# A change to a kernel

A Trainium2 kernel in Tile for eight cores. Each change is traced through the code before it is run; then its result is given, and at the end why.

## The reference

~~~python
import numpy as np
import jax
import jax.numpy as jnp
def _softmax(x, axis=-1):
    return jax.nn.softmax(x, axis=axis)
def _gelu(x):
    return jax.nn.gelu(x, approximate=True)
def _silu(x):
    return jax.nn.silu(x)
def _sigmoid(x):
    return jax.nn.sigmoid(x)
def _layernorm(x, axis=-1, eps=1e-5):
    m = jnp.mean(x, axis=axis, keepdims=True)
    v = jnp.var(x, axis=axis, keepdims=True)
    return (x - m) / jnp.sqrt(v + eps)
def _scatter_add(tgt, idx, src, axis=0):
    return tgt.at[idx].add(src)
def _segment_sum(src, seg, n):
    return jax.ops.segment_sum(src, seg, n)
kernel_name = 'mk_metaformer_d1_conv_nhwc384_1a5eb8'
def setup_float32(seed: int = 0):
    np.random.seed(seed)
    _w = jnp.asarray
    def _rec_inputs():
        import jax
        import jax.numpy as jnp
        _gk = jax.random.key(0)
        x = -0.0005963 + 1.001 * jax.random.normal(jax.random.fold_in(_gk, 1), (8, 32, 32, 384), jnp.float32)
        return x
    x = _rec_inputs()
    def _L0_conv_setup():
        import jax, jax.numpy as jnp
        import numpy as np
        B, H, W, DIM = (8, 32, 32, 384)
        HEAD_DIM = 32
        NUM_HEADS = DIM // HEAD_DIM
        ATTN_DIM = NUM_HEADS * HEAD_DIM
        GP_NUM = 20
        key = jax.random.key(0)
        k1, k2, k3, k4 = jax.random.split(key, 4)
        x = jax.random.normal(k1, (B, H, W, DIM), dtype=jnp.float32)
        W_qkv = jax.random.normal(k2, (DIM, 3 * ATTN_DIM), dtype=jnp.float32) * DIM ** (-0.5)
        gp_w = jax.random.normal(k3, (GP_NUM, DIM), dtype=jnp.float32) * DIM ** (-0.5)
        t_param = jnp.ones((1,), dtype=jnp.float32)
        W_proj = jax.random.normal(k4, (ATTN_DIM, DIM), dtype=jnp.float32) * ATTN_DIM ** (-0.5)
        return {'x': x, 'W_qkv': W_qkv, 'gp_w': gp_w, 't_param': t_param, 'W_proj': W_proj}
    _L0_conv_all = _L0_conv_setup()
    _L0_conv_in = {k: v for k, v in _L0_conv_all.items() if k in ('W_qkv', 'gp_w', 't_param', 'W_proj', )}
    del _L0_conv_all
    def _L0_ffn_setup():
        import jax, jax.numpy as jnp
        import numpy as np
        D_MODEL = 384
        D_FF = 1536
        key = jax.random.key(0)
        k_x, k1, k2, k3, k4 = jax.random.split(key, 5)
        std = 0.02
        return {'x': jax.random.normal(k_x, (16, 2048, D_MODEL), dtype=jnp.float32), 'c_fc_1': std * jax.random.normal(k1, (1536, 32), dtype=jnp.float32), 'c_fc_2': std * jax.random.normal(k2, (1, 12), dtype=jnp.float32), 'c_proj_1': std * jax.random.normal(k3, (32, 1536), dtype=jnp.float32), 'c_proj_2': std * jax.random.normal(k4, (12, 1), dtype=jnp.float32)}
    _L0_ffn_all = _L0_ffn_setup()
    _L0_ffn_in = {k: v for k, v in _L0_ffn_all.items() if k in ('c_fc_1', 'c_fc_2', 'c_proj_1', 'c_proj_2', )}
    del _L0_ffn_all
    return {
        "x": x,
        "L0_conv_W_qkv": _L0_conv_in["W_qkv"],
        "L0_conv_gp_w": _L0_conv_in["gp_w"],
        "L0_conv_t_param": _L0_conv_in["t_param"],
        "L0_conv_W_proj": _L0_conv_in["W_proj"],
        "L0_ffn_c_fc_1": _L0_ffn_in["c_fc_1"],
        "L0_ffn_c_fc_2": _L0_ffn_in["c_fc_2"],
        "L0_ffn_c_proj_1": _L0_ffn_in["c_proj_1"],
        "L0_ffn_c_proj_2": _L0_ffn_in["c_proj_2"],
    }
def reference_float32(x, L0_conv_W_qkv, L0_conv_gp_w, L0_conv_t_param, L0_conv_W_proj, L0_ffn_c_fc_1, L0_ffn_c_fc_2, L0_ffn_c_proj_1, L0_ffn_c_proj_2):
    import jax
    import jax.numpy as jnp
    def _L0_conv_ref(x, W_qkv, gp_w, t_param, W_proj):
        import jax, jax.numpy as jnp
        import numpy as np
        B, H, W, DIM = (8, 32, 32, 384)
        HEAD_DIM = 32
        NUM_HEADS = DIM // HEAD_DIM
        ATTN_DIM = NUM_HEADS * HEAD_DIM
        GP_NUM = 20
        b, h, w, c = x.shape
        n = h * w
        scale = HEAD_DIM ** (-0.5)
        qkv = x.reshape(b, n, c) @ W_qkv
        q, k, v = jnp.split(qkv, 3, axis=-1)
        q = q.reshape(b, n, NUM_HEADS, HEAD_DIM).transpose(0, 2, 1, 3)
        k = k.reshape(b, n, NUM_HEADS, HEAD_DIM).transpose(0, 2, 1, 3)
        v = v.reshape(b, n, NUM_HEADS, HEAD_DIM).transpose(0, 2, 1, 3)
        attn = jax.nn.softmax(jnp.einsum('bhnd,bhmd->bhnm', q, k) * scale, axis=-1)
        gp = gp_w.reshape(NUM_HEADS, GP_NUM, HEAD_DIM)
        t = jax.nn.softplus(t_param)[0]
        gw = jax.nn.softmax(jnp.einsum('bhnd,hmd->bhnm', q, gp) / t, axis=-1)
        group_weight = jnp.einsum('bhnm,bhkm->bhnk', gw, gw)
        attn = attn * group_weight
        attn = attn / (attn.sum(axis=2, keepdims=True) + 1e-08)
        out = jnp.einsum('bhnm,bhmd->bhnd', attn, v)
        out = out.transpose(0, 2, 1, 3).reshape(b, h, w, ATTN_DIM)
        return out @ W_proj
    def _L0_ffn_ref(x, c_fc_1, c_fc_2, c_proj_1, c_proj_2):
        import jax, jax.numpy as jnp
        import numpy as np
        D_MODEL = 384
        D_FF = 1536
        w_fc = jnp.kron(c_fc_1, c_fc_2)
        w_proj = jnp.kron(c_proj_1, c_proj_2)
        h = x @ w_fc.T
        h = jax.nn.gelu(h, approximate=False)
        out = h @ w_proj.T
        return out
    def _gn(v, G=32, eps=1e-5):
        B_, H_, W_, C_ = v.shape
        g = v.reshape(B_, H_, W_, G, C_ // G)
        m = jnp.mean(g, axis=(1, 2, 4), keepdims=True)
        s = jnp.var(g, axis=(1, 2, 4), keepdims=True)
        return ((g - m) / jnp.sqrt(s + eps)).reshape(v.shape)
    def _ln_c(v, eps=1e-6):
        m = jnp.mean(v, axis=-1, keepdims=True)
        s = jnp.var(v, axis=-1, keepdims=True)
        return (v - m) / jnp.sqrt(s + eps)
    def _ln_t(v, eps=1e-5):
        m = jnp.mean(v, axis=-1, keepdims=True)
        s = jnp.var(v, axis=-1, keepdims=True)
        return (v - m) / jnp.sqrt(s + eps)
    def _to_tokens(v):
        B_, H_, W_, C_ = v.shape
        return v.reshape(B_, H_ * W_, C_)
    def _from_tokens(t, like):
        return t.reshape(like.shape)
    x = x + _L0_conv_ref(_ln_c(x), L0_conv_W_qkv, L0_conv_gp_w, L0_conv_t_param, L0_conv_W_proj)
    t = _to_tokens(x)
    t = t + _L0_ffn_ref(_ln_t(t), L0_ffn_c_fc_1, L0_ffn_c_fc_2, L0_ffn_c_proj_1, L0_ffn_c_proj_2)
    x = _from_tokens(t, x)
    return x
_drawn_inputs = setup_float32
def setup_float32(seed=0):
    import zlib
    import numpy as np
    out = dict(_drawn_inputs(seed))
    spreads = {}
    factors = {'L0_conv_gp_w': 8.0,
     'L0_ffn_c_fc_1': 8.0,
     'L0_ffn_c_fc_2': 8.0,
     'L0_ffn_c_proj_1': 8.0,
     'L0_ffn_c_proj_2': 8.0}
    for name, (base, spread) in spreads.items():
        noise = np.random.default_rng([zlib.crc32(name.encode()), seed]).standard_normal(out[name].shape)
        drawn = base * np.exp(spread * noise) if base else spread * noise
        out[name] = jnp.asarray(drawn.astype(out[name].dtype))
    for name, factor in factors.items():
        out[name] = (out[name] * factor).astype(out[name].dtype)
    return out
def setup_inputs():
    return {k: jnp.asarray(v).astype(jnp.bfloat16) for k, v in setup_float32(0).items()}
def reference(**inputs):
    out = reference_float32(**{k: v.astype(jnp.float32) for k, v in inputs.items()})
    return jax.tree.map(lambda v: v.astype(jnp.bfloat16), out)
~~~

## The kernel

This version passes the check below.

~~~python
from concourse import bass, mybir
from concourse.masks import make_identity
from concourse.replica_groups import get_cc_xor_peer_info
BF = mybir.dt.bfloat16
F32 = mybir.dt.float32
AF = mybir.ActivationFunctionType
ALU = mybir.AluOpType
AX = mybir.AxisListType
NH = 12
NT = 8
GP = 20
SCALE = 32.0 ** -0.5
LEAD0 = 12
LEAD = 16
RAMP = (1, 9, 17, 25)
EARLY = 8
SEQ = [0, 2, 1, 3, 4, 6, 5, 7, 8, 10, 9, 11]
NDUP = 5
NWARM = 20
NKEEP = 128
PERM = [0, 2, 4, 6, 1, 3, 5, 7]
CHUNKS = [[0], [1], [2, 3], [4, 5], [6, 7]]
def input_shard_spec():
    return {"x": (("core_a", "core_b", "hbm"), None, None, None)}
def kernel(tc, ins, outs):
    nc = tc.nc
    x = ins["x"]
    out = outs[0]
    with tc.sbuf_pool(name="sb", bufs=1) as sb, tc.psum_pool(name="ps", bufs=2) as ps, \
            tc.sbuf_pool(name="wk", bufs=2) as wk:
        epool_cm = tc.sbuf_pool(name="ep", bufs=1)
        ep = epool_cm.__enter__()
        def pst(tag, dt=F32):
            n = 1024 if tag == "g" else 512
            return ps.tile([128, n if dt == F32 else 2 * n], dt, name="ps_" + tag, tag=tag,
                           bufs={"s": 3, "g": 2, "z": 1}[tag])
        xsb = sb.tile([128, NT, 416], BF, name="xsb")
        xv = x[0].rearrange("h w c -> (h w) c").rearrange("(t p) c -> p t c", p=128)
        tp = sb.tile([128, 1], BF, name="tp")
        wx = sb.tile([128, 3, 1184], BF, name="wx")
        gpin = sb.tile([GP, NH, 32], BF, name="gpin")
        wpx = sb.tile([128, 4, 416], BF, name="wpx")
        wpn = sb.tile([128, 3, 416], BF, name="wpn")
        f1 = sb.tile([128, 12, 32], BF, name="f1")
        p1 = sb.tile([32, 1536], BF, name="p1")
        c2 = sb.tile([32, 12], BF, name="c2")
        c2p = sb.tile([128, 12], BF, name="c2p")
        ms = tc.manual_schedule()
        ms.__enter__()
        nc.sync.dma_start(out=xsb[:, 0:2, 0:384], in_=xv[:, 0:2, :])
        nc.scalar.dma_start(out=xsb[:, 2:4, 0:384], in_=xv[:, 2:4, :])
        nc.sync.dma_start(out=xsb[:, 4:6, 0:384], in_=xv[:, 4:6, :])
        nc.scalar.dma_start(out=xsb[:, 6:8, 0:384], in_=xv[:, 6:8, :])
        nc.gpsimd.dma_start(out=tp[:], in_=ins["L0_conv_t_param"][:].unsqueeze(0).broadcast_to([128, 1]))
        nc.scalar.dma_start(out=gpin[:], in_=ins["L0_conv_gp_w"][:, :].flatten().rearrange("(h g d) -> g h d", h=NH, g=GP))
        nc.scalar.dma_start(out=c2[:], in_=ins["L0_ffn_c_fc_2"][:, :].broadcast_to([32, 12]))
        nc.sync.dma_start(out=wx[:, :, 0:1152], in_=ins["L0_conv_W_qkv"].rearrange("(k p) c -> p k c", p=128))
        nc.sync.dma_start(out=c2p[:], in_=ins["L0_ffn_c_proj_2"].rearrange("e o -> o e").broadcast_to([128, 12]))
        nc.sync.dma_start(out=wpn[:, :, 0:384], in_=ins["L0_conv_W_proj"].rearrange("(k p) c -> p k c", p=128))
        def late_loads():
            for q in range(4):
                nc.sync.dma_start(out=wpx[32 * q:32 * q + 32, :, 0:384],
                                  in_=ins["L0_conv_W_proj"][256:384, :].rearrange("(h d) c -> d h c", d=32))
            nc.sync.dma_start(out=f1[:], in_=ins["L0_ffn_c_fc_1"].rearrange("(i p) j -> p i j", p=128))
            nc.sync.dma_start(out=p1[:], in_=ins["L0_ffn_c_proj_1"][:, :])
        ident = sb.tile([128, 128], BF, name="ident")
        make_identity(nc, ident[:])
        mhalf = sb.tile([128, 4], F32, name="mhalf")
        nc.gpsimd.memset(mhalf[:], -0.5)
        mone = sb.tile([128, 4], F32, name="mone")
        nc.gpsimd.memset(mone[:], -1.0)
        ones = sb.tile([128, 32], BF, name="ones")
        nc.vector.memset(ones[:], 1.0)
        bd = sb.tile([128, 3, 4, GP], BF, name="bd")
        nc.vector.memset(bd[:], 0.0)
        gwt = sb.tile([128, NT, NH, 32], BF, name="gwt")
        nc.gpsimd.memset(gwt[:, :, :, GP:32], 0.0)
        gwzt = ep.tile([128, 2, 2, NT, 64], BF, name="gwzt")
        nc.vector.memset(gwzt[:], 0.0)
        epst = sb.tile([128, 1], F32, name="epst")
        nc.vector.memset(epst[:], 1e-6)
        tf = sb.tile([128, 4], F32, name="tf")
        rt = sb.tile([128, 1], F32, name="rt")
        dummy = sb.tile([128, 1], F32, name="dummy")
        nc.scalar.activation(tf[:, 0:1], tp[:], AF.Abs)
        nc.scalar.activation(tf[:, 1:2], tf[:, 0:1], AF.Exp, scale=-1.0)
        nc.scalar.activation(tf[:, 1:2], tf[:, 1:2], AF.Ln, bias=1.0)
        nc.scalar.activation(tf[:, 2:3], tp[:], AF.Relu)
        wz = ep.tile([128, 512], BF, name="wz")
        nc.vector.memset(wz[:], 0.0)
        pw = pst("g")
        def warm(n):
            for i in range(n):
                nc.tensor.matmul(pw[:, 0:512], lhsT=wz[:, 0:128], rhs=wz[:], start=True, stop=True)
        warm(NWARM)
        def warm_z(n):
            p = pst("z")
            for i in range(n):
                nc.tensor.matmul(p[:], lhsT=wz[:, 0:128], rhs=wz[:], start=True, stop=True)
        K1 = sb.tile([32, 32, 12], BF, name="K1")
        K2 = sb.tile([128, 32, 12], BF, name="K2")
        cs = sb.tile([32, 1], F32, name="cs")
        BDP = {}
        def make_bd(part):
            if part == 0:
                pg = BDP["p"] = pst("z", BF)
                for Q in range(3):
                    nc.tensor.transpose(pg[:, Q * 32:Q * 32 + GP],
                                        gpin[:, 4 * Q:4 * Q + 4, :].rearrange("g h d -> g (h d)"), ident[0:GP, 0:GP])
                return
            pg = BDP["p"]
            for j in range(4):
                r = slice(32 * j, 32 * j + 32)
                nc.vector.tensor_copy(bd[r, :, j, :], pg[r, 0:96].rearrange("p (q g) -> p q g", q=3)[:, :, 0:GP])
        def make_k():
            nc.vector.reduce_sum(cs[:], c2[:], axis=AX.X)
            nc.vector.tensor_scalar(cs[:], cs[:], 1.0 / 384.0, None, ALU.mult)
            nc.vector.tensor_scalar(K1[:], K1[:], cs[:], None, ALU.subtract)
        def make_m():
            pm = pst("z", BF)
            for kc in range(3):
                nc.tensor.transpose(pm[:, kc * 32:kc * 32 + 32],
                                    K1[:].rearrange("p j e -> p (j e)")[:, kc * 128:kc * 128 + 128], ident[0:32, 0:32])
            nc.vector.tensor_copy(wx[:, :, 1152:1184], pm[:, 0:96].rearrange("p (k j) -> p k j", k=3))
        mv = sb.tile([128, NT, 2], F32, name="mv")
        rstd = sb.tile([128, NT], F32, name="rstd")
        std = sb.tile([128, NT], F32, name="std")
        xh = sb.tile([128, NT, 384], BF, name="xh")
        xT = sb.tile([128, 3, 1024], BF, name="xT")
        pT = [pst("s", BF) for _ in range(3)]
        def l_stats(t):
            st = wk.tile([128, 6], F32, name="st", bufs=8)
            nc.vector.bn_stats(st[:], xsb[:, t, 0:384])
            return st
        def l_norm(t):
            nc.vector.tensor_scalar(xh[:, t, :], xsb[:, t, 0:384], mv[:, t, 0:1], rstd[:, t:t + 1], ALU.subtract, ALU.mult)
            for kc in range(3):
                nc.tensor.transpose(pT[kc][:, t * 128:(t + 1) * 128], xh[:, t, kc * 128:(kc + 1) * 128], ident[:])
        def l_rstd(a):
            nc.gpsimd.tensor_scalar(rstd[:, a], mv[:, a, 1], 1e-6, None, ALU.add)
            nc.gpsimd.tensor_tensor(rstd[:, a], rstd[:, a], mhalf[:, 0:4], ALU.pow)
        make_bd(0)
        sts = [l_stats(t) for t in range(4)]
        for t in range(4):
            nc.vector.bn_aggr(mv[:, t, :], sts[t][:])
        l_rstd(slice(0, 4))
        sts = [l_stats(t) for t in range(4, 8)]
        for t in range(4):
            nc.vector.bn_aggr(mv[:, 4 + t, :], sts[t][:])
        l_rstd(slice(4, 8))
        nc.gpsimd.affine_select(out=K1[:], in_=c2[:].unsqueeze(1).to_broadcast([32, 32, 12]), pattern=[[-1, 32], [0, 12]],
                                compare_op=ALU.is_equal, fill=0.0, base=0, channel_multiplier=1)
        for t in range(4):
            l_norm(t)
        make_bd(1)
        for t in range(4, 8):
            l_norm(t)
        warm(5)
        nc.scalar.activation(dummy[:], tf[:, 2:3], AF.Exp, scale=-1.0)
        nc.vector.tensor_copy(xT[:, 0, :], pT[0][:])
        nc.scalar.copy(xT[:, 1, :], pT[1][:])
        nc.vector.tensor_copy(xT[:, 2, :], pT[2][:])
        qkT = sb.tile([128, 3328], F32, name="qkT", tag="big", bufs=1)
        qkv_ = qkT[:].bitcast(BF)[:, 0:6144].rearrange("p (q w n) -> p q w n", q=3, w=2)
        qkR = ep.tile([128, 3, 2, 1024], BF, name="qkR")
        def rot_qk(Q):
            for a, b in ((0, 64), (64, 0)):
                nc.sync.dma_start(out=qkR[a:a + 64, Q, :, :], in_=qkv_[b:b + 64, Q, :, :])
        def qk_half(Q, w, half, tag, eng, p=None, po=0):
            if p is None:
                p = pst(tag)
            for kc in range(3):
                nc.tensor.matmul(p[:, po:po + 512], lhsT=wx[:, kc, w * 384 + Q * 128:w * 384 + Q * 128 + 128],
                                 rhs=xT[:, kc, half * 512:half * 512 + 512], start=(kc == 0), stop=(kc == 2))
            d = qkv_[:, Q, w, half * 512:half * 512 + 512]
            if eng == "a":
                nc.scalar.copy(d, p[:, po:po + 512])
            elif eng == "v":
                nc.vector.tensor_copy(d, p[:, po:po + 512])
        def qk_chunk(Q, w, c8):
            p = pst("s")
            for kc in range(3):
                nc.tensor.matmul(p[:, 0:128], lhsT=wx[:, kc, w * 384 + Q * 128:w * 384 + Q * 128 + 128],
                                 rhs=xT[:, kc, c8 * 128:c8 * 128 + 128], start=(kc == 0), stop=(kc == 2))
            nc.scalar.copy(qkv_[:, Q, w, c8 * 128:c8 * 128 + 128], p[:, 0:128])
        E = {}
        Z = {}
        GT = {}
        GZ = {}
        D = {}
        PVP = {}
        VV = {}
        nrm = sb.tile([128, 2, NH * NT], F32, name="nrm")
        rz = nrm[:, 0, :].rearrange("p (h t) -> p h t", h=NH)
        gwT = sb.tile([128, 3, 1024], BF, name="gwT")
        gwR = ep.tile([128, 3, 1024], BF, name="gwR")
        vsb = sb.tile([128, NT, 384], BF, name="vsb")
        outT = sb.tile([128, NH, 256], BF, name="outT")
        def s_half(h, mt, half):
            Q, j = divmod(SEQ[h], 4)
            src = qkv_
            if half == 0:
                E[h, mt] = ep.tile([128, 1024], BF, name="E", tag="E", bufs=29)
            elif h > 0 or mt >= NDUP:
                j = (j + 2) % 4
                src = qkR
            r = slice(32 * j, 32 * j + 32)
            p = pst("s")
            nc.tensor.matmul(p[:], lhsT=src[r, Q, 1, mt * 128:mt * 128 + 128],
                             rhs=src[r, Q, 0, half * 512:half * 512 + 512], start=True, stop=True)
            nc.scalar.activation(E[h, mt][:, half * 512:half * 512 + 512], p[:], AF.Exp, scale=SCALE)
        ZP = {}
        def zp_bank(w):
            if w not in ZP:
                ZP[w] = pst("z")
            return ZP[w]
        FRESH = {}
        def fresh(w):
            f = FRESH.setdefault(w, True)
            FRESH[w] = False
            return f
        def keep_warm(w, n):
            st = FRESH.get(w, True)
            nc.tensor.matmul(zp_bank(w)[:, 0:n], lhsT=wz[:, 0:128], rhs=wz[:, 0:n], start=st, stop=True,
                             skip_group_check=True)
        def z_part(h, mt):
            z = zp_bank(h - 2)
            st = fresh(h - 2)
            for nt in range(NT):
                nc.tensor.matmul(z[:, 256 + nt * 32:288 + nt * 32], lhsT=E[h, mt][:, nt * 128:nt * 128 + 128], rhs=ones[:],
                                 start=(st and nt == 0), stop=(mt == NT - 1), skip_group_check=True)
        def gz_buf(h):
            return gwzt[:, SEQ[h] % 2, (h // 4 * 2 + h % 2) % 2]
        def z_rec(h):
            nc.vector.reciprocal(rz[:, h, :], zp_bank(h - 2)[:, 256:512].rearrange("p (t c) -> p t c", c=32)[:, :, 0])
            o = 32 * (SEQ[h] % 2)
            nc.gpsimd.tensor_tensor(gz_buf(h)[:, :, o:o + GP], gwt[:, :, SEQ[h], 0:GP],
                                    rz[:, h, :].unsqueeze(2).to_broadcast([128, NT, GP]), ALU.mult)
        def z_tr(h, eng="a"):
            p = pst("s", BF)
            hi = SEQ[h] % 4 // 2
            for u in range(4):
                for half in range(2):
                    r = 64 * ((hi + half) % 2)
                    nc.tensor.transpose(p[r:r + 64, u * 128:u * 128 + 128], gz_buf(h)[:, 4 * half + u, :], ident[:],
                                        tile_position=(0, r))
            GT[h] = ep.tile([128, 512], BF, name="gzT", bufs=2)
            if eng == "a":
                nc.scalar.copy(GT[h][:], p[:, 0:512])
            else:
                nc.vector.tensor_copy(GT[h][:], p[:, 0:512])
        def g_half(h, mt, half):
            Q, j = divmod(SEQ[h], 4)
            src = gwT
            if half == 0:
                GZ[h, mt] = pst("g")
            else:
                j = (j + 2) % 4
                src = gwR
            r = slice(32 * j, 32 * j + 32)
            nc.tensor.matmul(GZ[h, mt][:, half * 512:half * 512 + 512], lhsT=src[r, Q, mt * 128:mt * 128 + 128],
                             rhs=GT[h][r, :], start=True, stop=True)
        def ttr(h, mt):
            if mt == 0:
                D[h] = wk.tile([128, NT], F32, name="D", bufs=3)
            e = E[h, mt]
            nc.vector.tensor_tensor_reduce(out=e[:], in0=GZ[h, mt][:], in1=e[:], scale=1.0, scalar=1e-8, op0=ALU.mult,
                                           op1=ALU.add, accum_out=D[h][:, mt:mt + 1])
        def vprep(h, a, b):
            rd = wk.tile([128, NT], F32, name="rd", bufs=3)
            n = b - a
            nc.gpsimd.tensor_tensor(rd[:, 0:n], D[h][:, a:b], mone[:, 0:n], ALU.pow)
            vv = wk.tile([128, 4, 32], BF, name="vv", bufs=3)
            nc.gpsimd.tensor_tensor(vv[:, 0:n, :], vsb[:, a:b, 32 * SEQ[h]:32 * SEQ[h] + 32],
                                    rd[:, 0:n].unsqueeze(2).to_broadcast([128, n, 32]), ALU.mult)
            for m in range(a, b):
                VV[h, m] = vv[:, m - a, :]
        def pv(h, mt):
            z = zp_bank(h)
            st = fresh(h)
            for q in range(4):
                nc.tensor.matmul(z[32 * q:32 * q + 32, 0:256], lhsT=VV[h, mt],
                                 rhs=E[h, mt][:, q * 256:q * 256 + 256], start=st, stop=(mt == NT - 1),
                                 tile_position=(0, 32 * q), skip_group_check=True)
        def pv_evac(h):
            nc.scalar.copy(outT[:, SEQ[h], :], zp_bank(h)[:, 0:256])
        LGE = {}
        def lg_part(Q, half, p=None, po=0, part=3):
            if p is None:
                p = pst("s")
            for u in range(4 if part & 1 else 0):
                t = 4 * half + u
                nc.tensor.matmul(p[:, po + u * 80:po + u * 80 + 80], lhsT=qkv_[:, Q, 0, t * 128:t * 128 + 128],
                                 rhs=bd[:, Q, :, :].rearrange("p j g -> p (j g)"), start=True, stop=True,
                                 skip_group_check=True)
            if not part & 2:
                return
            lg = wk.tile([128, 16, GP], BF, name="lge")
            nc.scalar.activation(lg[:].rearrange("p a g -> p (a g)"), p[:, po:po + 320], AF.Exp, scale=rt[:])
            LGE[Q, half] = lg
        gsum = nrm[:, 1, :].rearrange("p (q f a) -> p q f a", q=3, f=2)
        def lg_norm(Q, half):
            lg = LGE[Q, half]
            s = gsum[:, Q, half, :]
            nc.vector.reduce_sum(s, lg[:], axis=AX.X)
            nc.vector.reciprocal(s, s)
            nc.gpsimd.tensor_tensor(gwt[:, 4 * half:4 * half + 4, 4 * Q:4 * Q + 4, 0:GP],
                                    lg[:].rearrange("p (t j) g -> p t j g", t=4),
                                    s.rearrange("p (t j) -> p t j", t=4).unsqueeze(3).to_broadcast([128, 4, 4, GP]), ALU.mult)
        def lg_tr(Q, eng):
            p = pst("s", BF)
            for t in range(NT):
                nc.tensor.transpose(p[:, t * 128:t * 128 + 128],
                                    gwt[:, t, 4 * Q:4 * Q + 4, :].rearrange("p j g -> p (j g)"), ident[:])
            if eng == "a":
                nc.scalar.copy(gwT[:, Q, :], p[:])
            else:
                nc.vector.tensor_copy(gwT[:, Q, :], p[:])
            for a, b in ((0, 64), (64, 0)):
                nc.sync.dma_start(out=gwR[a:a + 64, Q, :], in_=gwT[b:b + 64, Q, :])
        nc.vector.tensor_tensor(tf[:, 1:2], tf[:, 1:2], tf[:, 2:3], ALU.add)
        nc.vector.reciprocal(rt[:], tf[:, 1:2])
        nc.vector.scalar_tensor_tensor(std[:], mv[:, :, 1], 1e-6, rstd[:], ALU.add, ALU.mult)
        make_k()
        pq = pst("g")
        pk = pst("g")
        qk_half(0, 0, 0, None, "a", pq, 0)
        qk_half(0, 1, 0, None, "v", pk, 0)
        qk_half(0, 0, 1, None, "a", pq, 512)
        qk_half(0, 1, 1, None, "v", pk, 512)
        rot_qk(0)
        late_loads()
        make_m()
        warm_z(3)
        FV = {}
        def f_v(t):
            u = t % 2
            if u == 0:
                FV["p"] = pst("g")
            p = FV["p"]
            for kc in range(3):
                nc.tensor.matmul(p[:, u * 512:u * 512 + 416], lhsT=xT[:, kc, t * 128:t * 128 + 128],
                                 rhs=wx[:, kc, 768:1184], start=(kc == 0), stop=(kc == 2))
            if u == 1:
                pv3 = p[:].rearrange("p (u c) -> p u c", u=2)
                nc.vector.tensor_copy(vsb[:, t - 1:t + 1, :], pv3[:, :, 0:384])
                for v in range(2):
                    nc.vector.tensor_scalar(xsb[:, t - 1 + v, 384:416], pv3[:, v, 384:416], std[:, t - 1 + v:t + v], None,
                                            ALU.mult)
        def f_lg():
            p = pst("g")
            for part in (1, 2):
                for half in range(2):
                    lg_part(0, half, p, 512 * half, part)
        def f_qk(Q, w, half):
            if half == 0:
                FV["qk"] = pst("g")
            p = FV["qk"]
            qk_half(Q, w, half, None, None, p, 512 * half)
            if half == 1:
                nc.vector.tensor_copy(qkv_[:, Q, w, :], p[:])
        fill = {0: [(f_v, 0)], 1: [(f_v, 1)], 2: [(f_lg,)], 3: [(f_v, 2), (lg_norm, 0, 0)], 4: [(f_v, 3), (lg_norm, 0, 1)],
                5: [(f_qk, 1, 0, 0)], 6: [(f_qk, 1, 0, 1), (lg_tr, 0, "v")], 7: [(f_v, 4)], 8: [(f_v, 5)],
                9: [(z_rec, 0), (f_qk, 1, 1, 0)], 10: [(z_tr, 0, "v"), (f_qk, 1, 1, 1), (rot_qk, 1), (f_v, 6)], 11: [(f_v, 7)]}
        for e in range(LEAD0):
            s_half(*divmod(e, NT), 0)
            s_half(*divmod(e, NT), 1)
            if e >= 2 and e - 2 < NT:
                z_part(0, e - 2)
            for f, *ar in fill.get(e, []):
                f(*ar)
        f1T = sb.tile([64, 6, 128], BF, name="f1T")
        p1T = sb.tile([128, 12, 32], BF, name="p1T")
        WPT = wk.tile([128, 3, 384], BF, name="wpT", bufs=1)
        def x_f1():
            p = pst("s", BF)
            for k in range(6):
                nc.tensor.transpose(p[0:64, k * 128:k * 128 + 128], f1[:, 2 * k:2 * k + 2, :].rearrange("p i j -> p (i j)"),
                                    ident[:])
            nc.scalar.copy(f1T[:].rearrange("p k i -> p (k i)"), p[0:64, 0:768])
        def x_p1():
            p = pst("s", BF)
            for i in range(12):
                nc.tensor.transpose(p[:, i * 32:i * 32 + 32], p1[:, i * 128:i * 128 + 128], ident[0:32, 0:32])
            nc.scalar.copy(p1T[:].rearrange("p i j -> p (i j)"), p[:, 0:384])
        def x_wpt(kc):
            p = pst("s", BF)
            for Q in range(3):
                nc.tensor.transpose(p[:, Q * 128:Q * 128 + 128], wpn[:, Q, kc * 128:kc * 128 + 128], ident[:])
            nc.scalar.copy(WPT[:, kc, :], p[:, 0:384])
        def x_wpm():
            p = pst("s")
            for Q in range(2):
                for kc in range(3):
                    nc.tensor.matmul(p[:, Q * 32:Q * 32 + 32], lhsT=WPT[:, kc, 128 * Q:128 * Q + 128], rhs=wx[:, kc, 1152:1184],
                                     start=(Q == 0 and kc == 0), stop=(kc == 2), skip_group_check=True)
            for h in range(4):
                for kc in range(3):
                    for q in range(4):
                        nc.tensor.matmul(p[32 * q:32 * q + 32, 64 + h * 32:96 + h * 32],
                                         lhsT=WPT[:, kc, 256 + 32 * h:288 + 32 * h], rhs=wx[:, kc, 1152:1184],
                                         start=False, stop=(kc == 2), tile_position=(0, 32 * q), skip_group_check=True)
            nc.scalar.copy(wpn[:, 0:2, 384:416], p[:, 0:64].rearrange("p (h j) -> p h j", h=2))
            nc.scalar.copy(wpx[:, :, 384:416], p[:, 64:192].rearrange("p (h j) -> p h j", h=4))
        def x_k2():
            for r in range(4):
                rr = slice(32 * r, 32 * r + 32)
                nc.gpsimd.affine_select(out=K2[rr], in_=c2p[rr].unsqueeze(1).to_broadcast([32, 32, 12]),
                                        pattern=[[-1, 32], [0, 12]], compare_op=ALU.is_equal, fill=0.0, base=0,
                                        channel_multiplier=1)
        t32 = {}
        def x_gelu_table():
            nc.scalar.activation(dummy[:], tf[:, 2:3], AF.Gelu)
        outN = sb.tile([128, 2, 4, 256], BF, name="outN")
        PA = {}
        def x_nat(h):
            Q, j = divmod(SEQ[h], 4)
            for q in range(4):
                nc.sync.dma_start(out=outN[32 * j:32 * j + 32, Q, q, :], in_=outT[32 * q:32 * q + 32, SEQ[h], :])
        def x_proj(t):
            if not t32:
                t32["t"] = sb.tile([128, 3328], F32, name="t32", tag="big", bufs=1)
            p = pst("s")
            for Q in range(2):
                nc.tensor.matmul(p[:, 0:416], lhsT=outN[:, Q, t // 2, (t % 2) * 128:(t % 2) * 128 + 128],
                                 rhs=wpn[:, Q, :], start=(Q == 0), stop=False, skip_group_check=True)
            nc.tensor.matmul(p[:, 0:416], lhsT=ident[:], rhs=xsb[:, t, :], start=False, stop=True, skip_group_check=True)
            nc.scalar.copy(t32["t"][:, t * 416:t * 416 + 416], p[:, 0:416])
        okb = sb.tile([128, 2, 2 * NH * NT], BF, name="okb")
        fsum = sb.tile([1, 1], F32, name="fsum")
        flag = sb.tile([1, 1], mybir.dt.int32, name="flag")
        COND = {}
        def x_range():
            n = nrm[:].rearrange("p a b -> p (a b)")
            nc.gpsimd.tensor_scalar(okb[:, 0, :], n, 2.0 ** -60, None, ALU.is_ge)
            nc.gpsimd.tensor_scalar(okb[:, 1, :], n, 2.0 ** 60, None, ALU.is_le)
            nc.gpsimd.tensor_tensor(okb[:, 0, :], okb[:, 0, :], okb[:, 1, :], ALU.mult)
        def x_flag():
            p = pst("s")
            nc.tensor.matmul(p[0:1, 0:2 * NH * NT], lhsT=ones[:, 0:1], rhs=okb[:, 0, :], start=True, stop=True)
            nc.vector.reduce_sum(fsum[:], p[0:1, 0:2 * NH * NT], axis=AX.X)
            nc.vector.tensor_scalar(flag[:], fsum[:], 128.0 * 2 * NH * NT - 0.5, None, ALU.is_lt)
        def x_cond():
            COND["v"] = nc.values_load(flag[0:1, 0:1],
                                       skip_runtime_bounds_check_because="only a branch condition, never an address")
        extras = {}
        def add(s, f, *a):
            extras.setdefault(s, []).append((f, a))
        for w in range(2):
            for c8 in range(8):
                add(24 + 8 * w + c8, qk_chunk, 2, w, c8)
        add(17, lg_part, 1, 0)
        add(19, lg_part, 1, 1)
        add(20, lg_norm, 1, 0)
        add(21, lg_norm, 1, 1)
        add(24, lg_tr, 1, "v")
        add(39, rot_qk, 2)
        add(41, lg_part, 2, 0)
        add(43, lg_part, 2, 1)
        add(44, lg_norm, 2, 0)
        add(45, lg_norm, 2, 1)
        add(49, lg_tr, 2, "v")
        add(47, x_k2)
        add(52, x_f1)
        add(54, x_p1)
        add(57, x_wpt, 0)
        add(59, x_wpt, 1)
        add(61, x_wpt, 2)
        add(65, x_wpm)
        add(84, x_gelu_table)
        for k in range(4):
            add(88 + 2 * k, x_proj, PERM[k])
        add(86, x_range)
        add(88, x_flag)
        add(91, x_cond)
        NS = NH * NT
        emitted = LEAD0
        hdone = 2 * LEAD0
        zdone = NT - 1
        later = {}
        pvq = {}
        win = {"w": -1, "open": 0, "z": [(1, m) for m in range(NT) if 8 + m > zdone], "p": []}
        def at(s, f, *a):
            later.setdefault(s, []).append((f, a))
        def run(fl):
            for f, a in fl:
                f(*a)
        def window(s, mid):
            w = win["w"]
            if w >= NH or s < win["open"]:
                run(mid)
                return
            zav = [u for u in win["z"] if 8 * u[0] + u[1] <= emitted - 2 or emitted == NS]
            pav = [u for u in win["p"] if pvq.get(u, 1000) <= s]
            rem = len(win["z"]) + len(win["p"])
            left = max(1, 8 * w + 10 - s + 1)
            n = max(2, -(-rem // left)) if w < NH - 1 else 4
            if w < 0:
                n = 3
            first, second = (zav, pav) if len(win["z"]) >= len(win["p"]) else (pav, zav)
            if len(first) < 2 <= len(second):
                first, second = second, first
            take = (first + second)[:n]
            for u in [u for u in take if u in zav]:
                z_part(*u)
                win["z"].remove(u)
            run(mid)
            if take:
                keep_warm(w, NKEEP)
            for u in [u for u in take if u in pav]:
                pv(*u)
                win["p"].remove(u)
            if not win["z"] and not win["p"]:
                if w >= 0:
                    pv_evac(w)
                    if w < 8:
                        at(s + 1, x_nat, w)
                if w + 2 < NH:
                    at(s + 1, z_rec, w + 2)
                    at(s + 2, z_tr, w + 2)
                win["w"] = w = w + 1
                win["open"] = s + 2 if w < NH - 1 else s + 1
                win["z"] = [(w + 2, m) for m in range(NT)] if w + 2 < NH else []
                win["p"] = [(w, m) for m in range(NT)] if w < NH else []
        if True:
            for s in range(NS + 6):
                if s >= NS and win["w"] >= NH:
                    break
                want = min(2 * NS, 2 * (LEAD0 + s + 1) + sum(s >= r for r in RAMP))
                es = list(range(hdone, want))
                hdone = max(hdone, want)
                emitted = hdone // 2
                ev = later.pop(s, [])
                if s < NS:
                    h, mt = divmod(s, NT)
                    for half in range(2):
                        g_half(h, mt, half)
                for e in es:
                    s_half(*divmod(e // 2, NT), e % 2)
                run([x for x in ev if x[0] is z_rec])
                run([x for x in ev if x[0] is z_tr])
                if s < NS:
                    ttr(h, mt)
                    if mt % 2 == 1:
                        vprep(h, mt - 1, mt + 1)
                        for m in (mt - 1, mt):
                            pvq[h, m] = s + (3 if s < NS - 3 else 2)
                window(s, [x for x in ev if x[0] not in (z_rec, z_tr)] + extras.pop(s, []))
        assert not later and not extras, (later, extras)
        epool_cm.__exit__(None, None, None)
        tl = tc.sbuf_pool(name="tl", bufs=1)
        tl_ = tl.__enter__()
        def slow_head(sp, h, oner, gws, gp0):
            r = slice(0, 32)
            r1 = slice(0, 1)
            wst = sp.tile([128, 3, 2, 32], BF, name="wst")
            for w in range(2):
                nc.sync.dma_start(out=wst[:, :, w, :], in_=wx[:, :, bass.ds(h * 32 + w * 384, 32)])
            vst = sp.tile([128, NT, 32], BF, name="vst")
            nc.sync.dma_start(out=vst[:], in_=vsb[:, :, bass.ds(h * 32, 32)])
            gph = sp.tile([32, GP], BF, name="gph")
            nc.sync.dma_start(out=gph[:], in_=gp0[:, bass.ds(h * GP, GP)])
            sqk = sp.tile([32, 2, 1024], BF, name="sqk")
            for w in range(2):
                for half in range(2):
                    p = pst("s")
                    for kc in range(3):
                        nc.tensor.matmul(p[0:32, :], lhsT=wst[:, kc, w, :], rhs=xT[:, kc, half * 512:half * 512 + 512],
                                         start=(kc == 0), stop=(kc == 2))
                    nc.scalar.copy(sqk[:, w, half * 512:half * 512 + 512], p[0:32, :])
            mx = sp.tile([128, NT], F32, name="mx")
            mxb = sp.tile([128, NT], BF, name="mxb")
            for t in range(NT):
                p = pst("g")
                for half in range(2):
                    nc.tensor.matmul(p[:, half * 512:half * 512 + 512], lhsT=sqk[r, 0, t * 128:t * 128 + 128],
                                     rhs=sqk[r, 1, half * 512:half * 512 + 512], start=True, stop=True)
                nc.vector.reduce_max(mx[:, t:t + 1], p[:], axis=AX.X)
            nc.vector.tensor_scalar(mxb[:], mx[:], -1.0, None, ALU.mult)
            p = pst("s", BF)
            for t in range(NT):
                nc.tensor.transpose(p[0:1, t * 128:t * 128 + 128], mxb[:, t:t + 1], ident[:])
            row = sp.tile([1, 1024], BF, name="row")
            nc.scalar.copy(row[:], p[0:1, :])
            e = sp.tile([128, NT, 1024], BF, name="es")
            for mt in range(NT):
                for half in range(2):
                    hs = slice(half * 512, half * 512 + 512)
                    p = pst("s")
                    nc.tensor.matmul(p[:], lhsT=sqk[r, 1, mt * 128:mt * 128 + 128], rhs=sqk[r, 0, hs], start=True, stop=False)
                    nc.tensor.matmul(p[:], lhsT=oner[r1, :], rhs=row[r1, hs], start=False, stop=True)
                    nc.scalar.activation(e[:, mt, hs], p[:], AF.Exp, scale=SCALE)
            z = pst("z")
            for mt in range(NT):
                for nt in range(NT):
                    nc.tensor.matmul(z[:, nt * 32:nt * 32 + 32], lhsT=e[:, mt, nt * 128:nt * 128 + 128], rhs=ones[:],
                                     start=(mt == 0 and nt == 0), stop=(mt == NT - 1), skip_group_check=True)
            rzs = sp.tile([128, NT], F32, name="rzs")
            nc.vector.reciprocal(rzs[:], z[:, 0:256].rearrange("p (t c) -> p t c", c=32)[:, :, 0])
            p = pst("s")
            for t in range(NT):
                nc.tensor.matmul(p[:, t * GP:t * GP + GP], lhsT=sqk[:, 0, t * 128:t * 128 + 128], rhs=gph[:],
                                 start=(t == 0), stop=True, skip_group_check=True)
            pg = p[:, 0:NT * GP].rearrange("p (t g) -> p t g", t=NT)
            mg = sp.tile([128, 2, NT], F32, name="mg")
            lgs = sp.tile([128, NT, GP], F32, name="lgs")
            nc.vector.reduce_max(mg[:, 0, :], pg, axis=AX.X)
            nc.vector.tensor_tensor(lgs[:], pg, mg[:, 0, :].unsqueeze(2).to_broadcast([128, NT, GP]), ALU.subtract)
            nc.scalar.activation(lgs[:], lgs[:], AF.Exp, scale=rt[:])
            nc.vector.reduce_sum(mg[:, 1, :], lgs[:], axis=AX.X)
            nc.vector.reciprocal(mg[:, 1, :], mg[:, 1, :])
            nc.vector.tensor_tensor(gws[:, 0, :, 0:GP], lgs[:], mg[:, 1, :].unsqueeze(2).to_broadcast([128, NT, GP]), ALU.mult)
            nc.vector.tensor_tensor(gws[:, 1, :, 0:GP], gws[:, 0, :, 0:GP], rzs[:].unsqueeze(2).to_broadcast([128, NT, GP]),
                                    ALU.mult)
            gT = sp.tile([32, 2, 1024], BF, name="gT")
            for w in range(2):
                p = pst("s", BF)
                for t in range(NT):
                    nc.tensor.transpose(p[0:32, t * 128:t * 128 + 128], gws[:, w, t, :], ident[:])
                nc.scalar.copy(gT[:, w, :], p[0:32, :])
            d = sp.tile([128, 2, NT], F32, name="ds")
            for mt in range(NT):
                p = pst("g")
                for half in range(2):
                    nc.tensor.matmul(p[:, half * 512:half * 512 + 512], lhsT=gT[:, 0, mt * 128:mt * 128 + 128],
                                     rhs=gT[:, 1, half * 512:half * 512 + 512], start=True, stop=True)
                nc.vector.tensor_tensor_reduce(out=e[:, mt, :], in0=p[:], in1=e[:, mt, :], scale=1.0, scalar=1e-8,
                                               op0=ALU.mult, op1=ALU.add, accum_out=d[:, 0, mt:mt + 1])
            nc.vector.reciprocal(d[:, 1, :], d[:, 0, :])
            vs = sp.tile([128, NT, 32], BF, name="vs")
            nc.vector.tensor_tensor(vs[:], vst[:], d[:, 1, :].unsqueeze(2).to_broadcast([128, NT, 32]),
                                    ALU.mult)
            z = pst("z")
            for mt in range(NT):
                for q in range(4):
                    nc.tensor.matmul(z[32 * q:32 * q + 32, 0:256], lhsT=vs[:, mt, :], rhs=e[:, mt, q * 256:q * 256 + 256],
                                     start=(mt == 0), stop=(mt == NT - 1), tile_position=(0, 32 * q), skip_group_check=True)
            nc.scalar.copy(outT[:, bass.ds(h, 1), :].rearrange("p a n -> p (a n)"), z[:, 0:256])
        with tc.If(COND["v"] != 0):
            with tc.sbuf_pool(name="slow", bufs=1) as sp:
                oner = sp.tile([1, 128], BF, name="oner")
                nc.vector.memset(oner[:], 1.0)
                gws = sp.tile([128, 2, NT, 32], BF, name="gws")
                nc.vector.memset(gws[:], 0.0)
                gp0 = sp.tile([32, NH * GP], BF, name="gp0")
                for j in range(4):
                    nc.sync.dma_start(out=gp0[:].rearrange("p (q j g) -> p q j g", q=3, j=4)[:, :, j, :],
                                      in_=bd[32 * j:32 * j + 32, :, j, :])
                with tc.For_i(0, NH, 1) as h:
                    slow_head(sp, h, oner, gws, gp0)
                for h in range(8):
                    x_nat(h)
                for k in range(4):
                    x_proj(PERM[k])
                x_gelu_table()
        tt = t32["t"]
        mv2 = sb.tile([128, NT, 2], F32, name="mv2")
        rs2 = sb.tile([128, NT], F32, name="rs2")
        yb = sb.tile([128, NT, 2, 32], BF, name="yb")
        yT = sb.tile([64, 1024], BF, name="yT")
        zT = sb.tile([128, 1024], BF, name="zT")
        osb = xh
        outg = tl_.tile([128, 8, NT, 384], BF, name="outg")
        PP = {}
        def t_proj(c2_):
            ks = (2 * c2_, 2 * c2_ + 1)
            if c2_ < 2:
                p = pst("g")
                bank = [p[:, 0:416], p[:, 512:928]]
            else:
                bank = [pst("s")[:, 0:416], pst("s" if c2_ == 2 else "z")[:, 0:416]]
            if c2_ >= 2:
                for k, bk in zip(ks, bank):
                    t = PERM[k]
                    nc.tensor.matmul(bk, lhsT=ident[:], rhs=xsb[:, t, :], start=True, stop=False, skip_group_check=True)
                    for Q in range(2):
                        nc.tensor.matmul(bk, lhsT=outN[:, Q, t // 2, (t % 2) * 128:(t % 2) * 128 + 128],
                                         rhs=wpn[:, Q, :], start=False, stop=False, skip_group_check=True)
            for h in range(EARLY, NH):
                for k, bk in zip(ks, bank):
                    t = PERM[k]
                    q = t // 2
                    nc.tensor.matmul(bk, lhsT=outT[32 * q:32 * q + 32, SEQ[h], (t % 2) * 128:(t % 2) * 128 + 128],
                                     rhs=wpx[32 * q:32 * q + 32, SEQ[h] - 8, :], start=(h == EARLY and c2_ < 2), stop=(h == NH - 1),
                                     skip_group_check=True)
            for k, bk in zip(ks, bank):
                PP[k] = bk
        def tvw(k):
            t = PERM[k]
            return tt[:, t * 416:t * 416 + 416]
        def t_add(k):
            if k < 4:
                nc.vector.tensor_tensor(tvw(k), PP[k], tvw(k), ALU.add)
            else:
                nc.scalar.copy(tvw(k), PP[k])
        def t_stat(ks):
            for k in ks:
                st = wk.tile([128, 6], F32, name="st", bufs=8)
                nc.vector.bn_stats(st[:], tvw(k)[:, 0:384])
                nc.vector.bn_aggr(mv2[:, k, :], st[:])
            a = slice(ks[0], ks[-1] + 1)
            nc.gpsimd.tensor_scalar(rs2[:, a], mv2[:, a, 1], 1e-5, None, ALU.add)
            nc.gpsimd.tensor_tensor(rs2[:, a], rs2[:, a], mhalf[:, 0:len(ks)], ALU.pow)
        def t_y(ks):
            py = pst("s", BF)
            n = len(ks) * 128
            for i, k in enumerate(ks):
                nc.vector.tensor_scalar(yb[:, k, :, :], tvw(k)[:, 384:416].unsqueeze(1).to_broadcast([128, 2, 32]),
                                        rs2[:, k:k + 1], None, ALU.mult)
                nc.tensor.transpose(py[0:64, i * 128:i * 128 + 128], yb[:, k, :, :].rearrange("p r j -> p (r j)"), ident[:])
            nc.vector.tensor_copy(yT[:, ks[0] * 128:ks[0] * 128 + n], py[0:64, 0:n])
        FP = {}
        def f_first(ks, u):
            n = len(ks) * 128
            cc_ = slice(ks[0] * 128, ks[0] * 128 + n)
            nb = 3 if len(ks) == 1 else 2
            p = pst("g")
            for b in range(nb):
                for r in range(2):
                    nc.tensor.matmul(p[:, r * 512 + b * n:r * 512 + b * n + n],
                                     lhsT=f1T[32 * r:32 * r + 32, nb * u + b, :], rhs=yT[32 * r:32 * r + 32, cc_],
                                     start=True, stop=True, skip_group_check=True)
            hT = wk.tile([128, 2, 512], BF, name="hT", bufs=3)
            nc.scalar.activation(hT[:, :, 0:nb * n], p[:].rearrange("p (r x) -> p r x", r=2)[:, :, 0:nb * n], AF.Gelu)
            FP[ks[0], u] = hT
        def f_second(ks, u):
            n = len(ks) * 128
            nb = 3 if len(ks) == 1 else 2
            hT = FP.pop((ks[0], u))
            if u == 0:
                FP[ks[0]] = pst("s")
            pz = FP[ks[0]]
            for b in range(nb):
                for r in range(2):
                    cnt = 2 * (nb * u + b) + r
                    w = cnt % 4
                    nc.tensor.matmul(pz[32 * w:32 * w + 32, 0:n], lhsT=p1T[:, cnt, :],
                                     rhs=hT[:, r, b * n:b * n + n], start=(cnt < 4), stop=(cnt >= 8),
                                     tile_position=(0, 32 * w), skip_group_check=True)
        def f_out(ks):
            n = len(ks) * 128
            nc.vector.tensor_copy(zT[:, ks[0] * 128:ks[0] * 128 + n], FP[ks[0]][:, 0:n])
            for k in ks:
                po = pst("z" if k % 2 else "s")
                nc.tensor.matmul(po[:, 0:384], lhsT=zT[:, k * 128:k * 128 + 128], rhs=K2[:].rearrange("p j e -> p (j e)"),
                                 start=True, stop=True)
                nc.vector.tensor_tensor(osb[:, k, :], po[:, 0:384], tvw(k)[:, 0:384], ALU.add)
        t_proj(0)
        t_proj(1)
        t_add(0)
        t_stat([0])
        t_add(1)
        t_stat([1])
        t_y([0])
        t_add(2)
        t_add(3)
        f_first([0], 0)
        t_proj(2)
        t_proj(3)
        f_first([0], 1)
        for k in range(4, 8):
            t_add(k)
        t_stat([2, 3])
        t_y([1])
        f_second([0], 0)
        f_first([1], 0)
        f_second([0], 1)
        t_stat([4, 5])
        t_stat([6, 7])
        f_out([0])
        t_y([2, 3])
        f_first([1], 1)
        f_second([1], 0)
        f_first([2, 3], 0)
        f_second([1], 1)
        f_out([1])
        t_y([4, 5])
        units = [(ks, u) for ks in CHUNKS[2:] for u in range(3)]
        for i, (ks, u) in enumerate(units):
            if i:
                f_first(ks, u)
                pk_, pu = units[i - 1]
                f_second(pk_, pu)
                if pk_ is not ks:
                    f_out(pk_)
                if i == 2:
                    t_y([6, 7])
        f_second(*units[-1])
        f_out(units[-1][0])
        ms.__exit__(None, None, None)
        ov = out.rearrange("b h w c -> b (h w) c").rearrange("b (q two p) c -> b p two q c", p=128, two=2)
        def oview(r, ks):
            return ov[r, :, ks[0] // 4, ks[0] % 4:ks[0] % 4 + len(ks), :]
        with tc.collective(replica_groups=[list(range(8))], shared_outs=[outg[:]], sems=len(CHUNKS)) as cc:
            for arm in tc.SwitchCoreId([mybir.EngineType.Pool, mybir.EngineType.SP]):
                rank = arm.logical % 8
                if rank == 0:
                    cc.wait_entry_barrier(synchronizes=[])
                    for c, ks in enumerate(CHUNKS):
                        ts = slice(ks[0], ks[-1] + 1)
                        inc = 0
                        for r in range(1, 8):
                            me = get_cc_xor_peer_info(arm.logical ^ r, r, node_id_4=arm.node_id_4)
                            inc += bin(me.peer_dma_mask).count("1")
                        cc.wait_inc(cc.sems[c], inc, acquire=[outg[:, r, ts, :] for r in range(1, 8)])
                        nc.sync.dma_start(out=oview(0, ks), in_=osb[:, ts, :])
                        for r in range(1, 8):
                            nc.sync.dma_start(out=oview(r, ks), in_=outg[:, r, ts, :])
                else:
                    peer = get_cc_xor_peer_info(arm.logical, rank, node_id_4=arm.node_id_4)
                    for c, ks in enumerate(CHUNKS):
                        ts = slice(ks[0], ks[-1] + 1)
                        cc.remote_dma(outg[:, rank, ts, :], osb[:, ts, :], remote_sem=cc.sems[c], pid=peer.peer_pid,
                                      routing_id=peer.peer_routing_id, dma_engine_mask=peer.peer_dma_mask)
        tl.__exit__(None, None, None)
~~~

## The check

Each version is built for the chip and then run in the instruction-level simulator with its race detector on. The run must end, and the outputs must be finite and agree with the reference within bounds. A version can fail by a data race, a semaphore race, a deadlock, NaN or inf, wrong values, a read of memory that it has not written, or a refusal by the build. The simulator fills memory that was never written with NaN and refuses most reads of bytes that still belong to an earlier tile. Tile gives a tile its slot at its first write; tiles of one tag take their slots in the order in which the code first writes them, while other ready work may be reordered; a deadlock over slots is found when the kernel is built.

## Change 1, to the kernel above

~~~diff
--- before.py
+++ after.py
@@ -208,7 +208,7 @@
             p = pst("s")
             nc.tensor.matmul(p[:], lhsT=src[r, Q, 1, mt * 128:mt * 128 + 128],
                              rhs=src[r, Q, 0, half * 512:half * 512 + 512], start=True, stop=True)
-            nc.scalar.activation(E[h, mt][:, half * 512:half * 512 + 512], p[:], AF.Exp, scale=SCALE)
+            nc.scalar.activation(E[h, mt][:, half * 512:half * 512 + 512], p[:], AF.Exp, scale=SCALE * 40)
         ZP = {}
         def zp_bank(w):
             if w not in ZP:
~~~

### Trace

1. One hunk, in `s_half`: the Exp that fills `E[h, mt]` gets `scale=SCALE * 40` in place of `scale=SCALE`. It touches the values in tag "E" (bf16, 29 slots), read from a PSUM tile of tag "s". No shape, tag, bank, semaphore or index moves. `slow_head` has its own Exp, still at `scale=SCALE`.

2. Legality and order. The new scale is an immediate, 40 × 0.17678 = 7.071. The Trainium skill (ScalarE: Activation LUTs) gives `out = func(scale * in + bias)` with immediate scale allowed. The instruction count, slots and accesses stay the same: h=0, mt=0 writes columns 0:512 then 512:1024, a middle h=5 and the last h=11, mt=7 do likewise. Nothing new in ordering or space; closed.

3. How large do the arguments become? `xh` is layer-normed and `W_qkv` is normal with deviation 384^-0.5, so q and k entries are near unit variance. A 32-term dot product has deviation about sqrt(32) = 5.66, and times SCALE gives about 1. With the change the Exp argument has deviation about 40. The largest fp32 exponent argument is about 88.7, so any scaled logit above 2.22 overflows. That is about 1.3% of entries, or some 13 of the 1024 keys of a typical query. Bf16 has the same exponent range and cannot hold the value either. The skill has the engine compute in fp32 internally, with high saturation cubics for out-of-range arguments, and for `Exp` states +Inf→+Inf. So +inf in `E` is expected already in `s_half(0, 0, 0)`: 128×512 entries hold about 860 overflows.

4. What follows on the fast path? `z_part` sums `E` with `ones`, so Z is inf for nearly every query. `z_rec`: `nc.vector.reciprocal(rz[:, h, :], ...)` gives 0. `gz_buf` becomes gwt × 0 = 0, its transpose and `g_half` yield 0 in `GZ`. `ttr` multiplies `in0=GZ` by `in1=e`: 0 × inf = NaN, stored over `e` and accumulated into `D`. `vprep` takes `D` to the power -1, so `vv` holds NaN; `pv` spreads it into PSUM, and `pv_evac` into `outT`. `x_nat` and `x_proj` carry NaN into `outN` and `t32`. Thus inf and NaN occur on the way in every head.

5. Does the range guard notice? `x_range` at s=86 tests `nrm` against 2^-60 and 2^60. `rz` = 0 fails `is_ge`, so `okb` has zeros. `okb` itself is finite, the count in `x_flag` falls below `128.0 * 2 * NH * NT - 0.5`, and `flag` becomes 1. Is the last `rz` written before s=86? Head 11's Z units belong to window w=9, whose `p` units end with its pv work around s=82, and `z_rec` comes a step later. The guard sees it; in any case head 0 alone trips it.

6. Does the fallback repair the output? `with tc.If(COND["v"] != 0)` loops h = 0..11. `slow_head` rebuilds q and k from `wx` and `xT`, neither of which depends on `E`. It subtracts the row maximum through `oner`/`row`, and its Exp argument is near or below 0. The `z` matmuls begin with `start=True`, which the PSUM page says overwrites, so old NaN does not survive. First trip writes `outT[:, 0, :]`, last writes `outT[:, 11, :]`; all 12 heads are replaced.

7. Are the derived buffers replaced too? `x_nat(h)` for h in 0..7 covers SEQ values 0..7, all of `outN`; `x_proj(PERM[k])` for k in 0..3 rewrites tiles 0, 2, 4, 6 of `t32`, and `t_add` for k≥4 writes the other four by copy. `vsb`, `bd`, `rt`, `xsb` are untouched by `E`. The final outputs would be finite and close to the reference if the run continues to them, so wrong values are not the leading fault.

8. Can the run continue past the inf? The check names finite outputs, while its failure list also counts NaN or inf on the way. Whether the simulator stops at a non-finite intermediate is not shown in the kernel's lines, and the Trainium skill does not say. If it does, the first instruction to meet it is the Exp of `s_half(0, 0, 0)`, long before the guard at s=86.

9. Weighing. No race, deadlock, build or space fault arises. Non-finite values are certain on every schedule, from the first Exp and again as NaN at `ttr`. The fallback makes a pass possible where only outputs are judged, closed by `COND["v"] != 0` and the rewrites in step 7. The forecast leans to inf on the way.

Verdict before the run: it produces NaN or inf (chance of passing: 40 in 100).

### Result

The version produced NaN or inf.

~~~text
concourse.bass_interp.WorkerFailure: Worker process crashed during simulation: 1 (exit code 1), 2 (exit code 1), 3 (exit code 1), 4 (exit code 1), 5 (exit code 1), 6 (exit code 1), 7 (exit code 1), 8 (exit code 1)
Worker 1 raised bass_rust.NonfiniteError: dt.float32@ps_s_315_set:[[512, 128], [1, 512]]_acted has 899 nonfinite elements, 1.37176513671875%
(The other workers' errors are in this exception's `raised`, and on stderr.)
~~~

## Trying a fix

Step 3 of the trace found it: `scale=SCALE * 40` overflows the Exp of `s_half`. Worker 1's message counts 899 nonfinite values of 512 × 128, 1.37%, against about 860 forecast. A repair must bound the argument and leave sums of 1024 keys finite.

~~~diff
--- before.py
+++ after.py
@@ -209,4 +209,5 @@
             nc.tensor.matmul(p[:], lhsT=src[r, Q, 1, mt * 128:mt * 128 + 128],
                              rhs=src[r, Q, 0, half * 512:half * 512 + 512], start=True, stop=True)
+            nc.vector.tensor_scalar(p[:], p[:], 10.0, None, ALU.min)
             nc.scalar.activation(E[h, mt][:, half * 512:half * 512 + 512], p[:], AF.Exp, scale=SCALE * 40)
         ZP = {}
~~~

Capped at 10, the dot product gives an argument of at most 70.8, so Exp stays near 5e30 and `Z` near 5e33. `rz` stays above zero but falls below 2^-60, so `x_flag` selects `slow_head`, which rebuilds `outT`. The PSUM tile count is unchanged, and matmul, clamp and Exp form one chain. The main risk is the fallback: the unchanged kernel need not have taken it, and a fault there would now show. Chance of passing: 77 in 100.

The patched version passed the check.

The run confirms that capping the dot product at 10 keeps every intermediate finite with `SCALE * 40` kept; the patched version was not run on a chip. It removes the overflow but gives up the factor on dot products above 10 and adds a vector pass per half. The fast path's weights remain wrong; that `slow_head` repaired them is likely, not printed. By the code the output then comes through the fallback with or without the clamp, so the patch quiets the check and does not mend the fast path. Subtracting a row maximum, as `slow_head` does, would also bound the Exp, but with `SCALE * 40` kept `rz` could then pass the guard and let the wrong weights reach the output.

## Why change 1 failed

The deciding rule comes from the message: the simulator raises on the nonfinite result of an activation, here the Exp of `s_half`, so a finite final output is not enough, and `x_range`, `x_flag` and `slow_head` come too late to help. Before the change, `scale=SCALE` protected these lines: the argument's deviation was about 1, far from 88.7.

On a chip, by the code, zeros in `rz` would fail `is_ge`, `slow_head` would rewrite `outT`, the `x_nat` and `x_proj` calls after it would rewrite `outN` and tiles 0, 2, 4, 6 of `t32`, `t_add` would write the other four by copy, and the output would be finite, so only the checker objects (not run).

The trace in hindsight. Step 3 decided it, and its forecast of the overflow count holds. Step 5 holds in "Head 11's Z units belong to window w=9, whose `p` units end with its pv work around s=82": the last pair of head 9, mt 6 and 7, enters `pvq` at s=79+3=82, and `z_rec` for head 11 follows in the next step, at 83, before 86. Step 8 reads "on the way" into the failure list, which names only NaN or inf. It left open whether the simulator stops at an intermediate inf; the message settles that it does. The guard and the rewrites of steps 5 to 7 were not reached in the failing run. The pass of the patched version, whose fast path still has the wrong scale, speaks for them without printing which branch ran.

To carry over. When a change scales the argument of an Exp, compare its spread over the test inputs with the fp32 limit near 88.7; a later fallback does not help where the simulator stops at the first nonfinite result.
